# Two-phase GroupNorm, 1×1 projection, gated multi-scale convolution and residual expansion, in raw Bass with hand-written semaphores

A Trainium2 kernel in raw Bass, reviewed for correctness before it was run.

## The reference

~~~python
import numpy as np
import jax
import jax.numpy as jnp
def _softmax(x, axis=-1):
    return jax.nn.softmax(x, axis=axis)
def _gelu(x):
    return jax.nn.gelu(x, approximate=True)
def _silu(x):
    return jax.nn.silu(x)
def _sigmoid(x):
    return jax.nn.sigmoid(x)
def _layernorm(x, axis=-1, eps=1e-5):
    m = jnp.mean(x, axis=axis, keepdims=True)
    v = jnp.var(x, axis=axis, keepdims=True)
    return (x - m) / jnp.sqrt(v + eps)
def _scatter_add(tgt, idx, src, axis=0):
    return tgt.at[idx].add(src)
def _segment_sum(src, seg, n):
    return jax.ops.segment_sum(src, seg, n)
kernel_name = 'mk_conv_preact_d1_conv_nhwc768_28fe0a'
def setup_inputs(seed: int = 0):
    np.random.seed(seed)
    _w = jnp.asarray
    def _rec_inputs():
        import jax
        import jax.numpy as jnp
        _gk = jax.random.key(seed)
        x = -4.65e-05 + 0.9999 * jax.random.normal(jax.random.fold_in(_gk, 1), (16, 64, 64, 768), jnp.float32)
        return x
    x = _rec_inputs()
    def _L0_conv_setup():
        import jax, jax.numpy as jnp
        import numpy as np
        B, H, W, D, R, E, K = (16, 64, 64, 768, 16, 4, 3)
        def conv2d(x, w, b):
            y = jax.lax.conv_general_dilated(x, w, window_strides=(1, 1), padding='SAME', dimension_numbers=('NCHW', 'OIHW', 'NCHW'))
            return y + b[None, :, None, None]
        key = jax.random.key(seed)
        ks = jax.random.split(key, 6)
        return {'x': jax.random.normal(ks[0], (B, H, W, D), jnp.float32), 'conv1_w': jax.random.normal(ks[1], (R, D, 1, 1), jnp.float32) * 0.02, 'conv1_b': jnp.zeros((R,), jnp.float32), 'convl_w': jax.random.normal(ks[2], (R, R, K, K), jnp.float32) * 0.05, 'convl_b': jnp.zeros((R,), jnp.float32), 'conv2_w': jax.random.normal(ks[3], (D, R, 1, 1), jnp.float32) * 0.05, 'conv2_b': jnp.zeros((D,), jnp.float32), 'H_w': jax.random.normal(ks[4], (E, R), jnp.float32) * 0.1, 'H_b': jnp.zeros((E,), jnp.float32)}
    _L0_conv_all = _L0_conv_setup()
    _L0_conv_in = {k: v for k, v in _L0_conv_all.items() if k in ('conv1_w', 'conv1_b', 'convl_w', 'convl_b', 'conv2_w', 'conv2_b', 'H_w', 'H_b', )}
    del _L0_conv_all
    return {
        "x": x,
        "L0_conv_conv1_w": _L0_conv_in["conv1_w"],
        "L0_conv_conv1_b": _L0_conv_in["conv1_b"],
        "L0_conv_convl_w": _L0_conv_in["convl_w"],
        "L0_conv_convl_b": _L0_conv_in["convl_b"],
        "L0_conv_conv2_w": _L0_conv_in["conv2_w"],
        "L0_conv_conv2_b": _L0_conv_in["conv2_b"],
        "L0_conv_H_w": _L0_conv_in["H_w"],
        "L0_conv_H_b": _L0_conv_in["H_b"],
    }
def reference(x, L0_conv_conv1_w, L0_conv_conv1_b, L0_conv_convl_w, L0_conv_convl_b, L0_conv_conv2_w, L0_conv_conv2_b, L0_conv_H_w, L0_conv_H_b):
    import jax
    import jax.numpy as jnp
    def _L0_conv_ref(x, conv1_w, conv1_b, convl_w, convl_b, conv2_w, conv2_b, H_w, H_b):
        import jax, jax.numpy as jnp
        import numpy as np
        B, H, W, D, R, E, K = (16, 64, 64, 768, 16, 4, 3)
        def conv2d(x, w, b):
            y = jax.lax.conv_general_dilated(x, w, window_strides=(1, 1), padding='SAME', dimension_numbers=('NCHW', 'OIHW', 'NCHW'))
            return y + b[None, :, None, None]
        xc = jnp.transpose(x, (0, 3, 1, 2))
        xc = conv2d(xc, conv1_w, conv1_b)
        pooled = jnp.mean(xc, axis=(2, 3))
        h = pooled @ H_w.T + H_b
        top2 = jnp.argsort(-h, axis=1)[:, :2]
        mask = jnp.zeros(h.shape, dtype=bool).at[jnp.arange(h.shape[0])[:, None], top2].set(True)
        g = jax.nn.softmax(jnp.where(mask, h, -jnp.inf), axis=1)
        experts = []
        for i in range(E):
            f = 2 ** i
            up = jax.image.resize(xc, (xc.shape[0], xc.shape[1], xc.shape[2] * f, xc.shape[3] * f), method='bilinear', antialias=False)
            up = conv2d(up, convl_w, convl_b)
            down = jax.image.resize(up, xc.shape, method='bilinear', antialias=False)
            experts.append(down)
        Es = jnp.stack(experts)
        gw = jnp.reshape(g, (E, g.shape[0], 1, 1, 1))
        out = jnp.sum(Es * gw, axis=0)
        out = conv2d(out, conv2_w, conv2_b)
        return jnp.transpose(out, (0, 2, 3, 1))
    def _gn(v, G=32, eps=1e-5):
        B_, H_, W_, C_ = v.shape
        g = v.reshape(B_, H_, W_, G, C_ // G)
        m = jnp.mean(g, axis=(1, 2, 4), keepdims=True)
        s = jnp.var(g, axis=(1, 2, 4), keepdims=True)
        return ((g - m) / jnp.sqrt(s + eps)).reshape(v.shape)
    def _ln_c(v, eps=1e-6):
        m = jnp.mean(v, axis=-1, keepdims=True)
        s = jnp.var(v, axis=-1, keepdims=True)
        return (v - m) / jnp.sqrt(s + eps)
    def _ln_t(v, eps=1e-5):
        m = jnp.mean(v, axis=-1, keepdims=True)
        s = jnp.var(v, axis=-1, keepdims=True)
        return (v - m) / jnp.sqrt(s + eps)
    def _to_tokens(v):
        B_, H_, W_, C_ = v.shape
        return v.reshape(B_, H_ * W_, C_)
    def _from_tokens(t, like):
        return t.reshape(like.shape)
    x = x + _L0_conv_ref(_gn(x), L0_conv_conv1_w, L0_conv_conv1_b, L0_conv_convl_w, L0_conv_convl_b, L0_conv_conv2_w, L0_conv_conv2_b, L0_conv_H_w, L0_conv_H_b)
    return x
_drawn_inputs = setup_inputs
def setup_inputs(seed=0):
    import zlib
    import numpy as np
    out = dict(_drawn_inputs(seed))
    spreads = {'L0_conv_conv1_b': (0.0, 0.372),
     'L0_conv_convl_b': (0.0, 0.283),
     'L0_conv_conv2_b': (0.0, 0.1),
     'L0_conv_H_b': (0.0, 0.8)}
    factors = {'L0_conv_H_w': 8.0}
    for name, (base, spread) in spreads.items():
        noise = np.random.default_rng([zlib.crc32(name.encode()), seed]).standard_normal(out[name].shape)
        drawn = base * np.exp(spread * noise) if base else spread * noise
        out[name] = jnp.asarray(drawn.astype(out[name].dtype))
    for name, factor in factors.items():
        out[name] = (out[name] * factor).astype(out[name].dtype)
    return out
~~~

## The kernel

A first version; none has passed the check yet.

The first phase streams each sample through twelve slots, takes group statistics with `bn_stats`, and folds the normalisation into the 768→16 weights and bias. The projected image is kept in `xc` for all 16 samples. The second phase collapses resize, 3×3 convolution and resize-back into five taps per axis for each expert. It mixes the taps with the sample's gates into banded matrices and convolves on TensorE. The result is expanded to 768 channels with hi/lo float32r pairs and added to x, of which samples 0 to 14 are loaded a second time.

~~~python
from contextlib import ExitStack
import concourse.bass as bass
from concourse import mybir
F32 = mybir.dt.float32
F32R = mybir.dt.float32r
ALU = mybir.AluOpType
ACT = mybir.ActivationFunctionType
AX = mybir.AxisListType
P = 128
B, HH, WW, D = 16, 64, 64, 768
R, E = 16, 4
G = 32
CG = D // G
KB = D // P
NH = P // R
NB = HH // NH
PIX = NB * WW
QN = 4
TILES = HH * WW // P
SPS = TILES // QN
CHUNKS = SPS // 2
SLOTS = 12
LOW = 8
TURNS = 3
LOOPS = (B - 1) // TURNS
STEPS = CHUNKS * KB
XT = 3
LEAD = 3
GN_EPS = 1e-5
LEFT, MID, RIGHT, LEFT_EDGE, RIGHT_EDGE = range(5)
NT = 5
UP, HERE, DOWN, FROM_ABOVE, FROM_BELOW, TOP, BOTTOM = range(7)
MAT_ROW_TAP = [LEFT, MID, RIGHT, LEFT, RIGHT, LEFT_EDGE, RIGHT_EDGE]
SAME, ABOVE, BELOW, FIRST, LAST = range(5)
MAT_MASK = [SAME, SAME, SAME, ABOVE, BELOW, FIRST, LAST]
def resize_taps():
    coef = []
    for e in range(E):
        f = 2 ** e
        sampled = [0] if f == 1 else [f // 2 - 1, f // 2]
        of_expert = []
        for d in (-1, 0, 1):
            inner = {-1: 0.0, 0: 0.0, 1: 0.0}
            first = last = 0.0
            for k in sampled:
                at = (k + d + 0.5) / f - 0.5
                low = int(at // 1)
                for offset, part in ((low, 1 - (at - low)), (low + 1, at - low)):
                    part /= len(sampled)
                    if not part:
                        continue
                    inner[offset] += part
                    if k + d >= 0 and offset <= 0:
                        first += part
                    if k + d < f and offset >= 0:
                        last += part
            of_expert.append([inner[-1], inner[0], inner[1], first - inner[0], last - inner[0]])
        coef.append(of_expert)
    return coef
def slot_place(i):
    return (i // 2) % 2, 2 * (i // 4) + i % 2
def column_ranges(ax):
    return {LEFT: (slice(1, WW), slice(0, WW - 1)), MID: (slice(0, WW), slice(0, WW)),
            RIGHT: (slice(0, WW - 1), slice(1, WW)), LEFT_EDGE: (slice(0, 1), slice(0, 1)),
            RIGHT_EDGE: (slice(WW - 1, WW), slice(WW - 1, WW))}[ax]
def blk_ranges(m):
    return {UP: (slice(1, NB), slice(0, NB - 1)), HERE: (slice(0, NB), slice(0, NB)),
            DOWN: (slice(0, NB - 1), slice(1, NB)), FROM_ABOVE: (slice(0, 1), slice(NB - 1, NB)),
            FROM_BELOW: (slice(NB - 1, NB), slice(0, 1)), TOP: (slice(0, 1), slice(0, 1)),
            BOTTOM: (slice(NB - 1, NB), slice(NB - 1, NB))}[m]
CONV = [(HERE, MID)] + [(m, a) for m in range(7) for a in range(NT) if (m, a) != (HERE, MID)]
def program(nc, x, conv1_w, conv1_b, convl_w, convl_b, conv2_w, conv2_b, H_w, H_b, out):
    slots_of = "b (q p j bb) w c -> b p j (bb w) q c"
    x_v = x.rearrange(slots_of, q=QN, p=2, j=4, bb=2)
    out_v = out.rearrange(slots_of, q=QN, p=2, j=4, bb=2)
    coef = resize_taps()
    ctx = ExitStack()
    scratch = ExitStack()
    with ctx:
        def sb(name, shape, dt=F32, stack=ctx):
            return stack.enter_context(nc.sbuf_tensor(name, shape, dt))
        def sem(name):
            return ctx.enter_context(nc.semaphore(name))
        x_low = sb("x_low", [P, LOW, QN, D])
        xc = sb("xc", [P, B, PIX])
        ident = sb("ident", [P, P])
        masks = sb("masks", [P, 5, NH, R])
        experts = sb("experts", [P, E, NT, NT, R])
        pooled = sb("pooled", [P, B])
        gates = sb("gates", [P, B, E])
        bias_l = sb("bias_l", [P, 1])
        bias_es = sb("bias_es", [P, B])
        small = sb("small", [P, 2, G])
        x_high = sb("x_high", [P, SLOTS - LOW, QN, D], stack=scratch)
        xT = sb("xT", [P, XT, QN, 2 * P], stack=scratch)
        w1T = sb("w1T", [P, KB, R], stack=scratch)
        w1 = sb("w1", [P, KB, 2, 2 * R], stack=scratch)
        group_sum = sb("group_sum", [P, G], stack=scratch)
        group_of = sb("group_of", [P, KB, G], stack=scratch)
        stats = sb("stats", [P, CHUNKS, G, 6], stack=scratch)
        moments = sb("moments", [P, CHUNKS, 2, G, 2], stack=scratch)
        ones = sb("ones", [P, P], stack=scratch)
        norm = sb("norm", [P, 6, G], stack=scratch)
        picked = sb("picked", [P, KB, G], stack=scratch)
        of_channel = sb("of_channel", [P, KB], stack=scratch)
        bias_1 = sb("bias_1", [P, 2], stack=scratch)
        sums = sb("sums", [P, 2], stack=scratch)
        gate_w = sb("gate_w", [P, E], stack=scratch)
        gate_b = sb("gate_b", [R, E], stack=scratch)
        w1_rep, other = (x_high[:, SLOTS - LOW - 1, i, :] for i in range(2))
        wl_raw = other[:, 0:R * 9].rearrange("p (o k) -> p o k", k=9)
        rows_of = other[:, R * 9:R * 9 + NT * 3 * R].rearrange("p (a d o) -> p a d o", a=NT, d=3)
        gate = x_high[0:B, 0, 0, 0:8 * E].rearrange("b (i e) -> b i e", i=8)
        gate_diag = x_high[0:B, 0, 1, 0:B * E].rearrange("b (s e) -> b s e", s=B)
        scratch.close()
        taps = sb("taps", [P, NT, NT, R])
        band = sb("band", [P, 7, NT, NH, R])
        es_hi = sb("es_hi", [P, PIX], F32R)
        es_lo = sb("es_lo", [P, PIX], F32R)
        es4 = sb("es4", [P, QN, PIX], F32R)
        spread = sb("spread", [P, QN, 2, P], F32R)
        w2 = sb("w2", [P, 2, D], F32R)
        b2 = sb("b2", [P, D], F32R)
        all_one = sb("all_one", [P, P], F32R)
        w2_raw = sb("w2_raw", [P, KB, R])
        row_kind = sb("row_kind", [P, 4])
        w2_rep = sb("w2_rep", [P, KB, P])
        w2_hi = sb("w2_hi", [P, D], F32R)
        w2_lo = sb("w2_lo", [P, D])
        b2_raw = sb("b2_raw", [P, D])
        xT_ps = ctx.enter_context(nc.psum_tensor("xT_ps", [P, XT, QN, 2 * P], F32))
        img_ps = ctx.enter_context(nc.psum_tensor("img_ps", [P, PIX], F32))
        misc_ps = ctx.enter_context(nc.psum_tensor("misc_ps", [P, 512], F32))
        flat_ps = xT_ps[:, :, :, :].rearrange("p n q c -> p n (q c)")
        add_ps = flat_ps[:, 0:2, 0:D]
        spread_ps = flat_ps[:, 2, :].rearrange("p (n c) -> p n c", n=2)
        img_v = img_ps[:, :].rearrange("p (k w) -> p k w", w=WW)
        xc_v = xc[:, :, :].rearrange("p b (k w) -> p b k w", w=WW)
        def slot(n):
            return x_low[:, n] if n < LOW else x_high[:, n - LOW]
        def chunk(n):
            half = x_low[:, n:n + 2] if n < LOW else x_high[:, n - LOW:n - LOW + 2]
            return half.rearrange("p s q c -> p (s q) c")
        loaded = [sem(f"loaded{n}") for n in range(SLOTS)]
        weights_in = sem("weights_in")
        consts_ready = sem("consts_ready")
        weights_ready = sem("weights_ready")
        w1_in_psum = sem("w1_in_psum")
        raw_used = sem("raw_used")
        stats_taken = sem("stats_taken")
        transposed = sem("transposed")
        xT_copied = sem("xT_copied")
        projected = sem("projected")
        moments_summed = sem("moments_summed")
        variance_ready = sem("variance_ready")
        deviation_ready = sem("deviation_ready")
        w1_ready = sem("w1_ready")
        xc_copied = sem("xc_copied")
        vector_step = sem("vector_step")
        pool_step = sem("pool_step")
        logits_done = sem("logits_done")
        logits_max = sem("logits_max")
        logits_exp = sem("logits_exp")
        gates_spread = sem("gates_spread")
        gate_rows = sem("gate_rows")
        gates_ready = sem("gates_ready")
        w2_in = sem("w2_in")
        w2_replicated = sem("w2_replicated")
        w2_transposed = sem("w2_transposed")
        w2_ready = sem("w2_ready")
        high_free = sem("high_free")
        taps_ready = sem("taps_ready")
        band_ready = sem("band_ready")
        conv_done = sem("conv_done")
        hi_ready = sem("hi_ready")
        lo_ready = sem("lo_ready")
        spread_done = sem("spread_done")
        es4_ready = sem("es4_ready")
        expanded = sem("expanded")
        added = sem("added")
        stored = [sem(f"stored{n}") for n in range(LOW)]
        block = ctx.enter_context(nc.Block())
        @block.sync
        def _(sp):
            def load(sample, i, n):
                p, j = slot_place(i)
                sp.dma_start(slot(n), x_v[sample, p, j]).then_inc(loaded[n], 16)
            def load_sample(loop, turn, first):
                for i in range(SPS):
                    at = SPS * turn + i
                    if not (first and at < SLOTS):
                        if i % 2 == 0:
                            last = (at - SLOTS) // 2 + 1
                            sp.wait_ge(transposed, loop * (TURNS * STEPS) + last * KB)
                    if first and at == SLOTS - 1:
                        sp.wait_ge(raw_used, 1)
                    load(loop * TURNS + turn, i, at % SLOTS)
            for turn in range(TURNS):
                load_sample(0, turn, True)
            with sp.Fori(1, LOOPS) as loop:
                for turn in range(TURNS):
                    load_sample(loop, turn, False)
            load_sample(LOOPS, 0, False)
            def store(order, sample, i):
                p, j = slot_place(i)
                sp.wait_ge(added, order * TILES + (i + 1) * QN)
                sp.dma_start(out_v[sample, p, j], slot(i)).then_inc(stored[i], 16)
            def reload(order, sample, i):
                sp.wait_ge(stored[i], order * 16 + 16)
                load(sample, i, i)
            def store_and_reload(order, sample, following):
                for i in range(SPS):
                    store(order, sample, i)
                    if i >= 2:
                        reload(order, following, i - 2)
                for i in (SPS - 2, SPS - 1):
                    reload(order, following, i)
            store_and_reload(0, B - 1, 0)
            with sp.Fori(1, B - 1) as order:
                store_and_reload(order, order - 1, order)
            for i in range(SPS):
                store(B - 1, B - 2, i)
            for i in range(SPS):
                sp.wait_ge(stored[i], 16 * B)
        @block.gpsimd
        def _(pool):
            done = [0]
            def link(ins):
                done[0] += 1
                ins.then_inc(pool_step, 1)
                pool.wait_ge(pool_step, done[0])
            wl_v = convl_w.rearrange("o i y x -> i o (y x)")
            w1_v = conv1_w.rearrange("r c y x -> r (c y x)")
            for h in range(NH):
                rows = slice(R * h, R * h + R)
                pool.dma_start(w1_rep[rows, :], w1_v).then_inc(weights_in, 16)
                pool.dma_start(wl_raw[rows, :, :], wl_v).then_inc(weights_in, 16)
                pool.dma_start(bias_l[rows, :], convl_b.unsqueeze(1)).then_inc(weights_in, 16)
                pool.dma_start(bias_1[rows, 0:1], conv1_b.unsqueeze(1)).then_inc(weights_in, 16)
                pool.dma_start(gate_w[rows, :], H_w.rearrange("e r -> r e"),
                               allow_slow_non_contiguous=True).then_inc(weights_in, 16)
            pool.dma_start(gate_b[:, :], H_b.partition_broadcast(R)).then_inc(weights_in, 16)
            link(nc.gpsimd.memset(ident[:, :], 0.0))
            link(nc.gpsimd.affine_select(out=ident[:, :], in_=ident[:, :], compare_op=ALU.not_equal, fill=1.0,
                                         base=0, pattern=[[-1, P]], channel_multiplier=1))
            link(nc.gpsimd.memset(group_of[:, :, :], 1.0))
            link(nc.gpsimd.affine_select(out=group_of[:, :, :], in_=group_of[:, :, :], compare_op=ALU.is_ge, fill=0.0,
                                         base=0, pattern=[[P, KB], [-CG, G]], channel_multiplier=1))
            link(nc.gpsimd.affine_select(out=group_of[:, :, :], in_=group_of[:, :, :], compare_op=ALU.is_ge, fill=0.0,
                                         base=CG - 1, pattern=[[-P, KB], [CG, G]], channel_multiplier=-1))
            link(nc.gpsimd.memset(masks[:, :, :, :], 1.0))
            for kind, shift in ((SAME, 0), (ABOVE, -1), (BELOW, 1), (FIRST, 0), (LAST, 0)):
                m = masks[:, kind]
                link(nc.gpsimd.affine_select(out=m, in_=m, compare_op=ALU.is_ge, fill=0.0, base=-R * shift,
                                             pattern=[[-R, NH], [0, R]], channel_multiplier=1))
                link(nc.gpsimd.affine_select(out=m, in_=m, compare_op=ALU.is_ge, fill=0.0, base=R * shift + R - 1,
                                             pattern=[[R, NH], [0, R]], channel_multiplier=-1))
            link(nc.gpsimd.memset(masks[:, FIRST, 1:NH], 0.0))
            link(nc.gpsimd.memset(masks[:, LAST, 0:NH - 1], 0.0))
            link(nc.gpsimd.memset(ones[:, :], 1.0 / (P * CHUNKS * 2)))
            nc.gpsimd.memset(w1[:, :, :, :], 0.0).then_inc(consts_ready, 1)
            pool.wait_ge(high_free, 1)
            pool.dma_start(w2_raw[:, :, :], conv2_w.rearrange("(k c) r y x -> c k (r y x)", k=KB)).then_inc(w2_in, 16)
            link(nc.gpsimd.memset(b2_raw[:, :], 0.0))
            for row in (0, 32):
                pool.dma_start(b2_raw[row:row + 1, :], conv2_b.unsqueeze(0)).then_inc(w2_in, 16)
            def bands(order):
                pool.wait_ge(taps_ready, order + 1)
                for m in range(7):
                    full = [P, NT, NH, R]
                    ins = nc.gpsimd.tensor_tensor(
                        out=band[:, m], in0=taps[:, MAT_ROW_TAP[m]].unsqueeze(2).broadcast_to(full),
                        in1=masks[:, MAT_MASK[m]].unsqueeze(1).broadcast_to(full), op=ALU.mult)
                ins.then_inc(band_ready, 1)
            bands(0)
            with pool.Fori(0, B - 1) as order:
                pool.wait_ge(conv_done, order + 1)
                bands(order + 1)
        @block.tensor
        def _(pe):
            pe.wait_ge(consts_ready, 1)
            pe.wait_ge(weights_in, (5 * NH + 1) * 16)
            for k in range(KB):
                last = nc.tensor.transpose(flat_ps[:, 0, k * P:(k + 1) * P], w1_rep[:, k * P:(k + 1) * P], ident[:, :])
            last.then_inc(w1_in_psum, 1)
            pe.wait_ge(weights_ready, 1)
            def transpose_step(loop, turn, step):
                c, k = divmod(step, KB)
                n = turn * STEPS + step
                buf = n % XT
                if k == 0:
                    for s in (2 * c, 2 * c + 1):
                        at = SPS * turn + s
                        pe.wait_ge(loaded[at % SLOTS], loop * 32 + (at // SLOTS + 1) * 16)
                if not (isinstance(loop, int) and loop == 0 and n < XT):
                    pe.wait_ge(xT_copied, loop * (TURNS * STEPS) + n - XT + 1)
                for q in range(QN):
                    for half in range(2):
                        last = nc.tensor.transpose(
                            xT_ps[:, buf, q, half * P:(half + 1) * P],
                            slot((SPS * turn + 2 * c + half) % SLOTS)[:, q, k * P:(k + 1) * P], ident[:, :])
                last.then_inc(transposed, 1)
            def project_step(loop, turn, step):
                c, k = divmod(step, KB)
                n = turn * STEPS + step
                pe.wait_ge(xT_copied, loop * (TURNS * STEPS) + n + 1)
                for q in range(QN):
                    last = nc.tensor.matmul(
                        img_ps[32 * q:32 * q + 32, 2 * P * (c // 2):2 * P * (c // 2 + 1)],
                        w1[:, k, c % 2, :], xT[:, n % XT, q, :],
                        start=(c % 2 == 0 and k == 0), stop=(c % 2 == 1 and k == KB - 1))
                last.then_inc(projected, 1)
            def sum_moments(loop, turn):
                for c in range(CHUNKS):
                    pe.wait_ge(stats_taken, loop * (TURNS * CHUNKS) + turn * CHUNKS + c + 1)
                    last = nc.tensor.matmul(misc_ps[:, 0:4 * G], ones[:, :],
                                            moments[:, c].rearrange("p m g t -> p (m g t)"),
                                            start=(c == 0), stop=(c == CHUNKS - 1))
                last.then_inc(moments_summed, 1)
            def project_sample(loop, turn, more):
                sum_moments(loop, turn)
                pe.wait_ge(w1_ready, loop * TURNS + turn + 1)
                for step in range(STEPS):
                    ahead = step + LEAD
                    if ahead < STEPS:
                        transpose_step(loop, turn, ahead)
                    elif more:
                        if turn + 1 < TURNS:
                            transpose_step(loop, turn + 1, ahead - STEPS)
                        else:
                            transpose_step(loop + 1, 0, ahead - STEPS)
                    project_step(loop, turn, step)
            for step in range(LEAD):
                transpose_step(0, 0, step)
            project_sample(0, 0, True)
            project_sample(0, 1, True)
            project_sample(0, 2, True)
            with pe.Fori(1, LOOPS) as loop:
                for turn in range(TURNS):
                    project_sample(loop, turn, True)
            project_sample(LOOPS, 0, False)
            pe.wait_ge(xc_copied, B)
            nc.tensor.matmul(misc_ps[0:B, 0:E], pooled[:, :], gate_w[:, :], start=True, stop=True).then_inc(logits_done, 1)
            pe.wait_ge(gate_rows, 1)
            nc.tensor.matmul(misc_ps[:, 64:64 + B * E], ones[0:B, :], gate_diag[:, :, :].rearrange("p b e -> p (b e)"),
                             start=True, stop=True).then_inc(gates_spread, 1)
            pe.wait_ge(w2_replicated, 1)
            for k in range(KB):
                last = nc.tensor.transpose(flat_ps[:, 0, k * P:(k + 1) * P], w2_rep[:, k, :], ident[:, :])
            last.then_inc(w2_transposed, 1)
            def conv_part(order, part):
                for m, ax in part:
                    blk_out, blk_in = blk_ranges(m)
                    col_out, col_in = column_ranges(ax)
                    last = nc.tensor.matmul(
                        img_v[:, blk_out, col_out], band[:, m, ax].rearrange("p h r -> p (h r)"),
                        xc_v[:, order, blk_in, col_in],
                        start=((m, ax) == CONV[0]), stop=((m, ax) == CONV[-1]))
                return last
            def spread_sample(order):
                pe.wait_ge(hi_ready, order + 1)
                pe.wait_ge(lo_ready, order + 1)
                for q in range(QN):
                    if q >= 2:
                        pe.wait_ge(es4_ready, order * QN + q - 1)
                    nc.tensor.matmul(spread_ps[:, q % 2, :], spread[:, q, 0, :], es_hi[:, :], start=True, stop=False)
                    nc.tensor.matmul(spread_ps[:, q % 2, :], spread[:, q, 1, :], es_lo[:, :],
                                     start=False, stop=True).then_inc(spread_done, 1)
            def expand_slot(order, i):
                p, j = slot_place(i)
                for q in range(QN):
                    n = i * QN + q
                    if i == 0:
                        pe.wait_ge(es4_ready, order * QN + q + 1)
                    if not (isinstance(order, int) and order == 0 and n < 2):
                        pe.wait_ge(added, order * TILES + n - 1)
                    for part in (slice(0, 512), slice(512, D)):
                        nc.tensor.matmul(add_ps[:, n % 2, part], all_one[:, :], b2[:, part], start=True, stop=False)
                        last = nc.tensor.matmul(add_ps[:, n % 2, part], es4[:, q, j * P:(j + 1) * P], w2[:, p, part],
                                                start=False, stop=True)
                    last.then_inc(expanded, 1)
            def expand_sample(order, following):
                for i in range(SPS):
                    expand_slot(order, i)
                    if following is not None and 3 <= i < 7:
                        if i == 3:
                            pe.wait_ge(band_ready, order + 2)
                        share = -(-len(CONV) // 4)
                        last = conv_part(following, CONV[(i - 3) * share:(i - 2) * share])
                        if i == 6:
                            last.then_inc(conv_done, 1)
            pe.wait_ge(w2_ready, 1)
            pe.wait_ge(band_ready, 1)
            conv_part(0, CONV).then_inc(conv_done, 1)
            spread_sample(0)
            expand_sample(0, 1)
            with pe.Fori(1, B - 1) as order:
                spread_sample(order)
                expand_sample(order, order + 1)
            spread_sample(B - 1)
            expand_sample(B - 1, None)
        @block.scalar
        def _(act):
            def project_sample(loop, turn):
                for step in range(STEPS):
                    n = turn * STEPS + step
                    act.wait_ge(transposed, loop * (TURNS * STEPS) + n + 1)
                    if not (isinstance(loop, int) and loop == 0 and n < XT):
                        act.wait_ge(projected, loop * (TURNS * STEPS) + n - XT + 1)
                    nc.scalar.copy(xT[:, n % XT], xT_ps[:, n % XT]).then_inc(xT_copied, 1)
                    if step == LEAD - 1:
                        act.wait_ge(variance_ready, loop * TURNS + turn + 1)
                        nc.scalar.activation(norm[:, 1, :], norm[:, 0, :], ACT.Sqrt).then_inc(deviation_ready, 1)
                act.wait_ge(projected, loop * (TURNS * STEPS) + (turn + 1) * STEPS)
                if isinstance(loop, int) and loop == LOOPS:
                    sample, at = B - 1, 0
                else:
                    sample, at = loop * TURNS + turn, loop * TURNS + turn + 1
                nc.scalar.activation(xc[:, at, :], img_ps[:, :], ACT.Identity, bias=bias_1[:, 1:2],
                                     accum_out=pooled[:, bass.ds(sample, 1)] if not isinstance(sample, int)
                                     else pooled[:, sample:sample + 1]).then_inc(xc_copied, 1)
            for turn in range(TURNS):
                project_sample(0, turn)
            with act.Fori(1, LOOPS) as loop:
                for turn in range(TURNS):
                    project_sample(loop, turn)
            project_sample(LOOPS, 0)
            act.wait_ge(logits_max, 1)
            nc.scalar.activation(gate[:, 3, :], gate[:, 0, :], ACT.Exp, bias=gate[:, 2, 0:1]).then_inc(logits_exp, 1)
            def split_sample(order):
                act.wait_ge(conv_done, order + 1)
                nc.scalar.activation(es_hi[:, :], img_ps[:, :], ACT.Identity,
                                     bias=bias_es[:, bass.ds(order, 1)]).then_inc(hi_ready, 1)
                for q in range(QN):
                    act.wait_ge(spread_done, order * QN + q + 1)
                    nc.scalar.copy(es4[:, q, :], spread_ps[:, q % 2, :]).then_inc(es4_ready, 1)
            act.wait_ge(gates_ready, 1)
            with act.Fori(0, B) as order:
                split_sample(order)
        @block.vector
        def _(dve):
            done = [0]
            base = [0]
            def link(ins):
                done[0] += 1
                ins.then_inc(vector_step, 1)
                dve.wait_ge(vector_step, base[0] + done[0])
            dve.wait_ge(consts_ready, 1)
            dve.wait_ge(w1_in_psum, 1)
            nc.vector.tensor_copy(w1T[:, :, :], flat_ps[:, 0, 0:D].rearrange("p (k m) -> p k m", k=KB)[:, :, 0:R])
            link(nc.vector.tensor_reduce(group_sum[:, :], w1_rep.rearrange("p (g c) -> p g c", g=G), AX.X, ALU.add))
            nc.vector.memset(sums[:, :], 0.0).then_inc(weights_ready, 1)
            def expert_taps():
                wl = wl_raw[:, :, :].rearrange("p o (y x) -> p y x o", y=3)
                for e in range(E):
                    for a in range(NT):
                        fresh = True
                        for d in range(3):
                            c = coef[e][d][a]
                            if c == 0.0:
                                continue
                            if fresh:
                                link(nc.vector.tensor_scalar(rows_of[:, a], wl[:, d], c, None, ALU.mult))
                            else:
                                link(nc.vector.scalar_tensor_tensor(rows_of[:, a], wl[:, d], c, rows_of[:, a],
                                                                    ALU.mult, ALU.add))
                            fresh = False
                        if fresh:
                            link(nc.vector.memset(rows_of[:, a], 0.0))
                    for a in range(NT):
                        fresh = True
                        into = experts[:, e, :, a, :]
                        for d in range(3):
                            c = coef[e][d][a]
                            if c == 0.0:
                                continue
                            if fresh:
                                link(nc.vector.tensor_scalar(into, rows_of[:, :, d, :], c, None, ALU.mult))
                            else:
                                link(nc.vector.scalar_tensor_tensor(into, rows_of[:, :, d, :], c, into,
                                                                    ALU.mult, ALU.add))
                            fresh = False
                        if fresh:
                            link(nc.vector.memset(into, 0.0))
            expert_taps()
            nc.vector.memset(bias_1[:, 1:2], 0.0).then_inc(raw_used, 1)
            mean, mean_sq = small[:, 0, :], small[:, 1, :]
            var, dev, inv, tmp = (norm[:, i, :] for i in range(4))
            rs, rs_mean = norm[:, 4, :], norm[:, 5, :]
            def take_stats(loop, turn):
                for c in range(CHUNKS):
                    for s in (2 * c, 2 * c + 1):
                        at = SPS * turn + s
                        dve.wait_ge(loaded[at % SLOTS], loop * 32 + (at // SLOTS + 1) * 16)
                    tiles = chunk((SPS * turn + 2 * c) % SLOTS)
                    for g in range(G):
                        ins = nc.vector.bn_stats(stats[:, c, g, :], tiles[:, :, g * CG:(g + 1) * CG])
                    if c == 0 and not (isinstance(loop, int) and loop == 0 and turn == 0):
                        dve.wait_ge(moments_summed, loop * TURNS + turn)
                    link(ins)
                    by_half = stats[:, c].rearrange("p g (t s) -> p g t s", t=2)
                    nc.vector.tensor_copy(moments[:, c, 0], by_half[:, :, :, 1])
                    link(nc.vector.tensor_tensor(moments[:, c, 1], by_half[:, :, :, 1], by_half[:, :, :, 1], ALU.mult))
                    nc.vector.scalar_tensor_tensor(moments[:, c, 1], by_half[:, :, :, 2], 1.0 / (2 * QN * CG // 2),
                                                   moments[:, c, 1], ALU.mult, ALU.add).then_inc(stats_taken, 1)
            def fold_norm(loop, turn):
                dve.wait_ge(moments_summed, loop * TURNS + turn + 1)
                link(nc.vector.tensor_reduce(small[:, :, :], misc_ps[:, 0:4 * G].rearrange("p (m g t) -> p m g t", m=2, t=2),
                                             AX.X, ALU.add))
                link(nc.vector.tensor_tensor(tmp, mean, mean, ALU.mult))
                link(nc.vector.tensor_tensor(var, mean_sq, tmp, ALU.subtract))
                nc.vector.tensor_scalar(var, var, 0.0, GN_EPS, ALU.max, ALU.add).then_inc(variance_ready, 1)
                dve.wait_ge(deviation_ready, loop * TURNS + turn + 1)
                link(nc.vector.reciprocal(inv, dev))
                link(nc.vector.tensor_tensor(tmp, inv, inv, ALU.mult))
                link(nc.vector.tensor_tensor(tmp, tmp, var, ALU.mult))
                link(nc.vector.tensor_scalar(tmp, tmp, -0.5, 1.5, ALU.mult, ALU.add))
                link(nc.vector.tensor_tensor(rs, inv, tmp, ALU.mult))
                link(nc.vector.tensor_tensor(rs_mean, rs, mean, ALU.mult))
                link(nc.vector.tensor_tensor(picked[:, :, :], rs.unsqueeze(1).broadcast_to([P, KB, G]), group_of[:, :, :], ALU.mult))
                link(nc.vector.tensor_reduce(of_channel[:, :], picked[:, :, :], AX.X, ALU.add))
                if not (isinstance(loop, int) and loop == 0 and turn == 0):
                    dve.wait_ge(xc_copied, loop * TURNS + turn)
                link(nc.vector.scalar_tensor_tensor(tmp, rs_mean, 1.0, group_sum[:, :], ALU.mult, ALU.mult,
                                                    accum_out=sums[:, 0:1]))
                link(nc.vector.tensor_tensor(bias_1[:, 1:2], bias_1[:, 0:1], sums[:, 0:1], ALU.subtract))
                for p in range(2):
                    ins = nc.vector.tensor_tensor(w1[:, :, p, p * R:(p + 1) * R], w1T[:, :, :],
                                                  of_channel[:, :].unsqueeze(2).broadcast_to([P, KB, R]), ALU.mult)
                ins.then_inc(w1_ready, 1)
            for turn in range(TURNS):
                take_stats(0, turn)
                fold_norm(0, turn)
            start = done[0]
            LINKS = TURNS * (2 * CHUNKS + 13)
            with dve.Fori(1, LOOPS) as loop:
                base[0] = (loop - 1) * LINKS
                for turn in range(TURNS):
                    take_stats(loop, turn)
                    fold_norm(loop, turn)
            assert done[0] - start == LINKS, done[0] - start
            base[0] = (LOOPS - 2) * LINKS
            take_stats(LOOPS, 0)
            fold_norm(LOOPS, 0)
            logits, rank, neg_max, expo, gate_of = gate[:, 0, :], gate[:, 1, :], gate[:, 2, 0:1], gate[:, 3, :], gate[:, 4, :]
            dve.wait_ge(logits_done, 1)
            link(nc.vector.scalar_tensor_tensor(logits, misc_ps[0:B, 0:E], 1.0 / (HH * WW), gate_b[:, :], ALU.mult, ALU.add))
            link(nc.vector.tensor_reduce(neg_max, logits, AX.X, ALU.max, negate=True))
            nc.vector.memset(rank, 0.0).then_inc(logits_max, 1)
            for j in range(E):
                dve.wait_ge(logits_max, 1)
                link(nc.vector.scalar_tensor_tensor(rank, logits, logits[:, j:j + 1], rank, ALU.is_lt, ALU.add))
                if j + 1 < E:
                    link(nc.vector.scalar_tensor_tensor(rank[:, j + 1:E], logits[:, j + 1:E], logits[:, j:j + 1],
                                                        rank[:, j + 1:E], ALU.is_equal, ALU.add))
            link(nc.vector.tensor_scalar(rank, rank, 1.5, None, ALU.is_lt))
            dve.wait_ge(logits_exp, 1)
            link(nc.vector.tensor_tensor(expo, expo, rank, ALU.mult))
            link(nc.vector.tensor_reduce(gate[:, 5, 0:1], expo, AX.X, ALU.add))
            link(nc.vector.reciprocal(gate[:, 6, 0:1], gate[:, 5, 0:1]))
            link(nc.vector.tensor_scalar(gate_of, expo, gate[:, 6, 0:1], None, ALU.mult))
            nc.vector.tensor_tensor(gate_diag[:, :, :], gate_of.unsqueeze(1).broadcast_to([B, B, E]),
                                    ident[0:B, 0:B].unsqueeze(2).broadcast_to([B, B, E]), ALU.mult).then_inc(gate_rows, 1)
            dve.wait_ge(gates_spread, 1)
            table = misc_ps[:, 64:64 + B * E].rearrange("p (e b) -> p b e", e=E)
            whole = float(P * CHUNKS * 2)
            nc.vector.tensor_scalar(gates[:, 0, :], table[:, B - 1, :], whole, None, ALU.mult)
            link(nc.vector.tensor_scalar(gates[:, 1:B, :], table[:, 0:B - 1, :], whole, None, ALU.mult))
            link(nc.vector.tensor_reduce(bias_es[:, :], gates[:, :, :], AX.X, ALU.add))
            link(nc.vector.tensor_scalar(bias_es[:, :], bias_es[:, :], bias_l[:, 0:1], None, ALU.mult))
            nc.vector.memset(small[:, 0, 0:1], 0.0).then_inc(gates_ready, 1)
            nc.vector.memset(small[:, 0, 1:2], 0.0).then_inc(high_free, 1)
            dve.wait_ge(w2_in, 3 * 16)
            full = [P, KB, NH, R]
            nc.vector.tensor_copy(w2_rep[:, :, :].rearrange("p k (n r) -> p k n r", n=NH),
                                  w2_raw[:, :, :].unsqueeze(2).broadcast_to(full)).then_inc(w2_replicated, 1)
            for p in range(2):
                for part in range(2):
                    link(nc.vector.tensor_tensor(row_kind[:, 2 * p + part:2 * p + part + 1],
                                                 masks[:, SAME, 2 * part + p, 0:1], masks[:, SAME, 4 + 2 * part + p, 0:1], ALU.add))
            nc.vector.memset(all_one[:, :].bitcast(F32), 1.0)
            link(nc.vector.memset(spread[:, :, :, :].bitcast(F32), 0.0))
            for q in range(QN):
                own = ident[:, 2 * R * q:2 * R * (q + 1)]
                for part in range(4):
                    nc.vector.tensor_copy(spread[:, q, part // 2, 2 * R * part:2 * R * (part + 1)], own)
            dve.wait_ge(w2_transposed, 1)
            link(nc.vector.tensor_copy(w2_hi[:, :], flat_ps[:, 0, 0:D]))
            link(nc.vector.tensor_tensor(w2_lo[:, :], flat_ps[:, 0, 0:D], w2_hi[:, :].bitcast(F32), ALU.subtract))
            w2_part = w2_rep[:, :, :].rearrange("p k m -> p (k m)")
            for p in range(2):
                link(nc.vector.tensor_scalar(w2_part, w2_lo[:, :], row_kind[:, 2 * p + 1:2 * p + 2], None, ALU.mult))
                link(nc.vector.scalar_tensor_tensor(w2[:, p, :], w2_hi[:, :].bitcast(F32), row_kind[:, 2 * p:2 * p + 1],
                                                    w2_part, ALU.mult, ALU.add))
            link(nc.vector.tensor_copy(b2[:, :], b2_raw[:, :]))
            nc.vector.tensor_tensor(b2[32:64, :], b2_raw[32:64, :], b2[32:64, :].bitcast(F32),
                                    ALU.subtract).then_inc(w2_ready, 1)
            def gated_taps(order):
                for e in range(E):
                    g = gates[:, order, e:e + 1]
                    flat = "p a x r -> p (a x r)"
                    of_e, all_e = experts[:, e].rearrange(flat), taps[:, :, :, :].rearrange(flat)
                    if e == 0:
                        ins = nc.vector.tensor_scalar(all_e, of_e, g, None, ALU.mult)
                    else:
                        ins = nc.vector.scalar_tensor_tensor(all_e, of_e, g, all_e, ALU.mult, ALU.add)
                    if e < E - 1:
                        link(ins)
                ins.then_inc(taps_ready, 1)
            def low_half(order):
                dve.wait_ge(hi_ready, order + 1)
                nc.vector.scalar_tensor_tensor(es_lo[:, :], img_ps[:, :], bias_es[:, bass.ds(order, 1)],
                                               es_hi[:, :].bitcast(F32), ALU.add, ALU.subtract).then_inc(lo_ready, 1)
            def add_sample(order, more):
                if more:
                    dve.wait_ge(band_ready, order + 1)
                    gated_taps(order + 1)
                for i in range(SPS):
                    if more and i == SPS - 1:
                        low_half(order + 1)
                    uses = -(-(B * SPS - i) // SLOTS)
                    dve.wait_ge(loaded[i], (order + uses) * 16)
                    for q in range(QN):
                        n = i * QN + q
                        dve.wait_ge(expanded, order * TILES + n + 1)
                        nc.vector.tensor_tensor(slot(i)[:, q, :], slot(i)[:, q, :], add_ps[:, n % 2, :],
                                                ALU.add).then_inc(added, 1)
            gated_taps(0)
            low_half(0)
            start, before = done[0], base[0]
            with dve.Fori(0, B - 1) as order:
                base[0] = before + order * (E - 1)
                add_sample(order, True)
            assert done[0] - start == E - 1
            base[0] = before + (B - 2) * (E - 1)
            add_sample(B - 1, False)
_INPUTS = ["x", "L0_conv_conv1_w", "L0_conv_conv1_b", "L0_conv_convl_w", "L0_conv_convl_b",
           "L0_conv_conv2_w", "L0_conv_conv2_b", "L0_conv_H_w", "L0_conv_H_b"]
def kernel(**inputs):
    import numpy as np
    import concourse.bacc as bacc
    from concourse import mybir as mb
    from concourse.bass_utils import run_bass_kernel_spmd
    nc = bacc.Bacc("TRN2", target_bir_lowering=False, num_devices=1)
    arrays, args = {}, []
    for name in _INPUTS:
        a = np.ascontiguousarray(inputs[name])
        arrays[f"in_{name}"] = a
        args.append(nc.dram_tensor(f"in_{name}", a.shape, mb.dt.from_np(a.dtype), kind="ExternalInput").ap())
    args.append(nc.dram_tensor("out", (B, HH, WW, D), F32, kind="ExternalOutput").ap())
    program(nc, *args)
    result = run_bass_kernel_spmd(nc, [arrays], core_ids=[0])
    return result.results[0]["out"]
~~~

## The check

The check is the build for the chip, then a run in the instruction-level simulator with its race detector on. The run must end, and the outputs must be finite and agree with the reference within bounds. The ways it can end:

A. it passes
B. a data race: two accesses to the same memory (SBUF, PSUM or DRAM) that nothing orders, a PSUM bank conflict among them
C. a semaphore race: a wait that different increments can meet, or an increment or clear that is not ordered with a wait and can change what the wait sees
D. deadlock or hang: instructions wait on each other for ever, whether the build finds the cycle, the simulator stops, or the run times out
E. NaN or inf turns up in an output or on the way
F. wrong values: finite, but they differ from the reference by more than the check allows
G. a read of memory that was never written or still holds another tile's data, or an access out of bounds
H. the build refuses the kernel: no space, an operand or instruction that the hardware rules do not allow, or a check of the builder such as low-precision accumulation
I. the chip stops the program with an error

## The review, before the run

**Slots in phase 1.** A load waits only on `transposed`, yet VectorE also reads the slot for `bn_stats`. Transposes run `LEAD = 3` steps ahead and a chunk has six. The last transpose of any chunk therefore follows that sample's `sum_moments`, which waits for every `stats_taken`. Both readers are ordered before the refill. The wait `loop * 72 + last * KB` with `last = (at - 12) // 2 + 1` names the previous occupant: 330 for the first load of sample 15, against a total of 360 by then. Each loop loads every slot twice, matching `loop * 32`.

**Raw weights in slot 11.** `raw_used` holds that load until the PE transposes and the tap arithmetic have finished. `weights_in` counts 5·8+1 = 41 DMAs, and PE waits for 656.

**xT and xT_ps.** The three buffers are guarded by `xT_copied >= n-2` and `projected >= n-2`. `img_ps`, `w1` and `bias_1` are rewritten only after `xc_copied >= N`, passed on through `w1_ready`. ACT stops for `variance_ready` after copy 2. PE has already issued those three transposes, so there is no cycle.

**Link counts.** Each sample has 8 + 13 = 21 links, so `LINKS` is 63. After four trips the base is 189, and the total agrees. In phase 2 each trip has 3 links, and the base advances by 3.

**Aliased scratch.** The phase-2 tensors need 58,320 bytes and lie over `x_high` and `xT` only (61,440 bytes). `ones`, `gate_w` and `gate_b` lie beyond. `high_free` comes after `gates_spread`, hence after every phase-1 reader. `gate` and `gate_diag` lie under `taps` and `band`, which are written later.

**SBUF space.** The first allocation set is 141,188 + 71,496 = 212,684 bytes per partition. The Trainium skill's SBUF page leaves about 208 KiB, or 212,992 bytes. Against that figure it fits with about 300 bytes to spare before alignment.

**PSUM.** 6 + 1 + 1 = 8 banks. The four projection groups open together sit in different quadrants. The second column half starts only after the first has stopped, and clearing bits keeps data (the skill's PSUM page). The convolution's first matmul covers all 512 columns. `added >= order*32 + n - 1` protects the two `add_ps` buffers. `es4_ready` protects `spread_ps`. DVE reads `img_ps` only after `hi_ready`, so it does not meet ACT in that bank.

**Phase 2 cycle.** Taps wait for `band_ready`. Bands wait for `conv_done` and `taps_ready`. The next convolution runs within slots 3–6, and `low_half` comes before slot 7. Nothing there waits on slot 7. `uses` is 11 for all eight low slots, so the first add waits for 176. Each reload waits for its own `stored[i]`, and the final wait of 256 matches 16 stores.

**Values.** Each `bn_stats` half has 96 elements, matching the 1/96 factor, and `ones` is 1/1024. `"p (e b) -> p b e"` reproduces the reference's reshape of the gates, which is not a transpose. The order permutation (sample 15 first) is the same in `xc`, `gates`, `bias_es` and the stores. Edge taps treat clamped resize and zero padding separately. `row_kind` and `spread` give all four hi/lo products. Ties in the top-2 follow index order.

**Uninitialised reads.** `w1`, `b2_raw`, `spread` and `rank` are cleared before partial writes. Everything else is fully written.

**Least trusted.** The float32r operands come first: `all_one[:, :].bitcast(F32)` and the `spread` memset are written as fp32 and consumed as float32r. A builder check on producers could object, though 1.0 and 0.0 are exact in either format. Next are the dynamic scalar pointers such as `gates[:, order, e:e+1]`, the 3-D `bn_stats` input and the tight SBUF. No line shown contradicts them.

Chances: A 0.63, B 0.08, C 0.02, D 0.03, E 0.02, F 0.05, G 0.03, H 0.13, I 0.01.

Forecast: A

## The result

The version passed the check.

## Why

No earlier try and no run with a part left out is shown. The passing check and the code carry the explanation, and every slip below is not run.

**Slot refill.** A slot has two readers, `bn_stats` on VectorE and the transposes on TensorE, but the load waits only on `transposed`. This is enough because of TensorE's program order. Before a sample's own loop, at most `LEAD = 3` of its steps have been transposed, and a chunk has `KB = 6`. Every chunk's last transpose therefore follows `sum_moments(loop, turn)`, which waits for all four `stats_taken` of that sample. Dropping the `+ 1` from `last = (at - SLOTS) // 2 + 1` would release a slot one chunk early. The DMA would race the transposes and, for a sample's first chunk, `bn_stats` as well.

**Look-ahead against the norm.** In ScalarE's code, the wait on `projected` and the copy come before `act.wait_ge(variance_ready, ...)` and the Sqrt. In TensorE's code, the wait on `w1_ready` comes before the projections that raise `projected`. With `LEAD` equal to `XT`, copies 0 to 2 need no projection of the current sample. With `LEAD = 4`, copy 3 of the first sample would wait for `projected >= 1`. TensorE would wait for `w1_ready`, and VectorE for the `deviation_ready` that ScalarE gives after that copy. That is a cycle.

**Weights and image.** `dve.wait_ge(xc_copied, loop * TURNS + turn)` stands before `bias_1` and `w1` are rewritten, and `w1_ready` passes that order on to TensorE's writes of `img_ps`. ScalarE's program order points the same way: the image copy stands before the next sample's Sqrt, which gives the `deviation_ready` that VectorE awaits first. Whether the pass needs the wait on `xc_copied` was not run.

**Link counts.** A sample makes 4·2 + 13 = 21 links, so three make 63, and an assert checks it. After four trips `base[0] = (LOOPS - 2) * LINKS` is 189, because `done` already holds one trip. A base too low would let old increments meet the waits.

**Reused scratch.** The second-phase tensors take 58,320 bytes over `x_high` and `xT`, which take 61,440. Pool waits on `high_free`. VectorE's own later writes stand after `gates_spread`. By then the projections, the Exp and the matmul that reads `gate_diag` have finished.

**PSUM in phase 2.** The two `add_ps` buffers occupy banks 0 to 3, `spread_ps` banks 4 and 5. `pe.wait_ge(added, order * TILES + n - 1)` frees the buffer used two tiles before. `es4_ready` does the same for `spread_ps`. A later sample's convolution overwrites `img_ps` only after `spread_sample` has waited for both `hi_ready` and `lo_ready`, so both readers are done. `low_half` waits for `hi_ready`, which keeps VectorE and ScalarE apart in that bank.

**Values.** The `rearrange("p (e b) -> p b e", e=E)` repeats the reference's reshape of the gates. Sample 15 comes first in `xc`, `gates`, `bias_es` and the stores alike. `row_kind` and `spread` together give the four hi/lo products.

**Not settled.** The pass shows that the builder accepted the float32r operands and the space, but not by what margin. The numerical margin is not shown either, nor whether the hi/lo split was needed to stay inside the bounds.

## On a chip

The Trainium skill's page on ScalarE activation LUTs says that Sqrt and Exp are table approximations; the Newton step in `fold_norm` refines the Sqrt, but nothing refines the Exp in the gates, so their error on a chip is not run. How float32r matmuls round on silicon, and thus how much the hi/lo split recovers, rests on nothing shown.

## The review in hindsight

The forecast of A was right. The step that decided it was working out why `transposed` alone may release a slot that VectorE also reads: "The last transpose of any chunk therefore follows that sample's `sum_moments`, which waits for every `stats_taken`." That order is not written in the load's wait and has to be derived from `LEAD` and `KB`. The ScalarE stop at `variance_ready` has to be derived likewise, from `LEAD` and `XT`; the review closed it by noting that TensorE has already issued the three transposes.

The largest doubt, 0.13 for a refusal by the build, rested on float32r producers, dynamic scalar pointers, the `bn_stats` input and the space. The space could have been taken one step further than "about 300 bytes to spare before alignment". Six small tensors (`bias_l`, `of_channel`, `bias_1`, `sums`, `gate_w`, `gate_b`) are not multiples of 32 bytes, and rounding each up to 32 adds 116 bytes, which still fits. The allocator's real rounding is not shown, so this would have lowered the doubt without removing it.

## What to carry to other kernels

Where a buffer has two readers and its refill waits on one of them, check from the semaphore waits and the program order around them whether the other has finished, using the real look-ahead and chunk sizes. Where one engine copies for a pipeline and also computes a value that the pipeline's next stage needs, count how many copies it can make before that stage has run. For a running step counter inside a loop, count the links per trip and check the base both in the loop and after it.
